# A change to a kernel

A Trainium2 kernel in raw Bass. Each change is traced through the code before it is run; then its result is given, and at the end why.

## The inputs

From the reference program:

~~~python
kernel_name = 'mk_decoder_postln_d1_seqx_r8_0a999d'
~~~

The reference program's inputs, by name, type and shape:

~~~text
x: float32 [16, 128, 256]
ctx_2048: float32 [16, 128, 256]
L0_attn_Wq: float32 [256, 2048]
L0_attn_bq: float32 [2048]
L0_attn_Wk: float32 [256, 512]
L0_attn_bk: float32 [512]
L0_attn_Wv: float32 [256, 512]
L0_attn_bv: float32 [512]
L0_attn_Wo: float32 [2048, 256]
L0_attn_bo: float32 [256]
L0_xattn_Wh: float32 [2, 128, 128]
L0_xattn_wg_w: float32 [256, 256]
L0_xattn_wo_w: float32 [256, 256]
L0_xattn_gn_gamma: float32 [256]
L0_xattn_gn_beta: float32 [256]
L0_ffn_gate_weight: float32 [64, 256]
L0_ffn_inv_mapping: int32 [8, 8]
L0_ffn_mask_up_W: float32 [8, 256, 8]
L0_ffn_gate_W: float32 [8, 176, 256]
L0_ffn_gate_qa: float32 [8, 8, 8, 256]
L0_ffn_gate_qb: float32 [8, 8, 176, 8]
L0_ffn_gate_scale: float32 [8, 176]
L0_ffn_up_W: float32 [8, 176, 256]
L0_ffn_up_qa: float32 [8, 8, 8, 256]
L0_ffn_up_qb: float32 [8, 8, 176, 8]
L0_ffn_up_scale: float32 [8, 176]
L0_ffn_down_W: float32 [8, 256, 176]
L0_ffn_down_qa: float32 [8, 8, 8, 176]
L0_ffn_down_qb: float32 [8, 8, 256, 8]
L0_ffn_down_scale: float32 [8, 256]
L0_ffn_sh_gate_W: float32 [352, 256]
L0_ffn_sh_up_W: float32 [352, 256]
L0_ffn_sh_down_W: float32 [256, 352]
~~~

## The kernel

This version passes the check below. Parts that the changes do not touch are left out, as marked.

~~~python
from contextlib import ExitStack
import concourse.bass as bass
from concourse import mybir
from concourse.alu_op_type import AluOpType as ALU
F32 = mybir.dt.float32
F32R = mybir.dt.float32r
ACT = mybir.ActivationFunctionType
AX = mybir.AxisListType
P = 128
B, S, D = 16, 128, 256
DK = D // P
H, KV, DH = 16, 4, 128
G = H // KV
PAIR = 2
TURNS = B // PAIR
TOK = PAIR * S
XH, HD = 2, 128
E, F, TOPK, I, R = 64, 8, 6, 176, 8
LN_EPS, GN_EPS = 1e-5, 1e-3
FK = E
CT = 512
CHUNKS = B * S // CT
TT = CT // P
# ... lines 24 to 27 left out
        self.hi, self.lo = hi, lo
    def __getitem__(self, at):
        return Split(self.hi[at], self.lo[at])
    def rearrange(self, *a, **k):
        return Split(self.hi.rearrange(*a, **k), self.lo.rearrange(*a, **k))
def product(pe, out, left, right, first=True, last=True, **more):
    pe.matmul(out, left.hi, right.hi, start=first, stop=False, **more)
    pe.matmul(out, left.hi, right.lo, start=False, stop=False, **more)
    return pe.matmul(out, left.lo, right.hi, start=False, stop=last, **more)
# ... lines 37 to 40 left out
    def sb(self, name, cols, dt=F32, parts=P):
        return self.ctx.enter_context(self.nc.sbuf_tensor(f"{self.stage}_{name}", [parts, cols], dt))
# ... lines 43 to 46 left out
    def sem(self, name):
        self.sems.append(self.nc.alloc_semaphore(name=f"{self.stage}_{name}"))
        return self.sems[-1]
# ... lines 50 to 54 left out
def self_attention(nc, a, r1, stats1, ident, cross_w, ctxT0):
    m = Memory(nc, "att")
    with m.ctx:
# ... lines 58 to 65 left out
        xT = m.split("xT", DK * TOK)
# ... lines 67 to 69 left out
        V = m.split("V", PAIR * KV * DH)
# ... lines 71 to 75 left out
        bias = [m.sb(f"bias{b}", G) for b in range(PAIR)]
        stats, r_now = m.sb("stats", PAIR * 6), m.sb("r_now", PAIR * D)
# ... lines 78 to 91 left out
        o_ready, o_hi, o_lo = m.sem("o_ready"), m.sem("o_hi"), m.sem("o_lo")
        acc_ready, r_ready, stats_ready, kept_ready = (
            m.sem("acc_ready"), m.sem("r_ready"), m.sem("stats_ready"), m.sem("kept_ready"))
        SCALE = float(DH) ** -0.5
# ... lines 96 to 156 left out
        def _(pool):
# ... lines 158 to 160 left out
            def split_chunk():
                n, at = waiting.pop(0)
                dst = chunks[at][1]
# ... lines 164 to 167 left out
            def normalise(g, j):
                for b in range(PAIR):
                    pool.wait_ge(share_ready, job(g, j, b))
                    p3 = probs[j % 2][b][:, :].rearrange("p (h k) -> p h k", h=G)
                    each = share[j % 2][b][:, :].rearrange("p (h o) -> p h o", o=1).to_broadcast([P, G, S])
                    pool.tensor_tensor(p3, p3, each, ALU.mult).then_inc(prob_ready, 1)
# ... lines 174 to 195 left out
        def _(pe):
# ... lines 197 to 232 left out
            def turn(g, last, weights):
# ... lines 234 to 239 left out
                def out_project(j):
# ... lines 241 to 246 left out
                    for b in range(PAIR):
                        for h in range(G):
                            mm = product(pe, acc[:, b * D:(b + 1) * D],
# ... lines 250 to 252 left out
                                         skip_group_check=True)
                    if j == KV - 1:
                        mm.then_inc(acc_ready, 1)
                for j in range(KV):
# ... lines 257 to 284 left out
                    for b in range(PAIR):
                        pe.wait_ge(pt_lo, job(g, j, b))
                        product(pe, mix[b][:, :], V[:, (b * KV + j) * DH:(b * KV + j + 1) * DH],
                                PT[b][:, :]).then_inc(o_ready, 1)
# ... lines 289 to 304 left out
        def _(act):
            def high_x(g):
                act.wait_ge(xT_in, g * 16 + 16)
                act.activation(xT.hi[:, :], xT32[:, :], ACT.Copy).then_inc(xT_hi, 1)
            high_x(0)
            def high_weights(n):
                act.wait_ge(w_in[n % 4], 16 * (n // 4 + 1))
                act.activation(chunks[n][1].hi, stage[n % 4][:, :], ACT.Copy).then_inc(w_hi, 1)
# ... lines 313 to 315 left out
            def unit_part(what, g, n):
                if what[0] == "V" or n % 2:
                    act.wait_ge(proj_ready, unit(g, n))
                if what[0] == "V":
                    ins = act.activation(V.hi[:, what[1] * 512:(what[1] + 1) * 512], proj(n)[:, :], ACT.Copy)
                elif n % 2:
                    for h in range(2):
                        dst, b = half_out(what, h)
                        ins = act.activation(dst, proj(n)[:, h * TOK:(h + 1) * TOK], ACT.Identity, bias=b)
                else:
                    return
                ins.then_inc(proj_act, 1)
            def exps(g, j, b):
                act.wait_ge(bias_ready, job(g, j, b))
                p_, m_ = probs[j % 2][b], mass[j % 2][b]
                for h in range(G):
                    c = slice(h * S, (h + 1) * S)
                    ins = act.activation(p_[:, c], score[b][:, c], ACT.Exp, bias=bias[b][:, h:h + 1],
                                         scale=SCALE, accum_out=m_[:, h:h + 1])
                ins.then_inc(exp_ready, 1)
# ... lines 336 to 341 left out
            def turn(g, last):
                n = 0
                for j in range(KV):
                    def high_p(b):
                        act.wait_ge(pt_ready, job(g, j, b))
                        act.activation(PT[b].hi[:, :], mix[b][:, :], ACT.Copy).then_inc(pt_hi, 1)
# ... lines 348 to 364 left out
                    for b in range(PAIR):
                        act.wait_ge(o_ready, job(g, j, b))
                        act.activation(OT.hi[:, :].rearrange("p (h b q) -> p h b q", h=G, b=PAIR)[:, :, b, :],
                                       mix[b][:, :].rearrange("p (h q) -> p h q", h=G), ACT.Identity,
                                       bias=bv[:, j:j + 1]).then_inc(o_hi, 1)
# ... lines 370 to 377 left out
        def _(dve):
            def low_x(g):
                dve.wait_ge(xT_hi, g + 1)
                dve.tensor_tensor(xT.lo[:, :], xT32[:, :], xT.hi[:, :].bitcast(F32), ALU.subtract).then_inc(xT_lo, 1)
            low_x(0)
            def low_weights(n):
                dst = chunks[n][1]
                dve.wait_ge(w_hi, n + 1)
                dve.tensor_tensor(dst.lo, stage[n % 4][:, :], dst.hi.bitcast(F32), ALU.subtract).then_inc(w_lo, 1)
# ... lines 387 to 389 left out
            def unit_part(what, g, n):
                if what[0] == "V":
                    dve.wait_ge(proj_act, taken(g, n, 1))
                    at = slice(what[1] * 512, (what[1] + 1) * 512)
                    ins = dve.tensor_tensor(V.lo[:, at], proj(n)[:, :], V.hi[:, at].bitcast(F32), ALU.subtract)
                elif n % 2 == 0:
                    dve.wait_ge(proj_ready, unit(g, n))
                    for h in range(2):
                        dst, b = half_out(what, h)
                        ins = dve.tensor_scalar(dst, proj(n)[:, h * TOK:(h + 1) * TOK], b, None, ALU.add)
                else:
                    return
                ins.then_inc(proj_dve, 1)
            def maxima(g, j, b):
# ... lines 404 to 407 left out
                dve.tensor_scalar(bias[b][:, :], top[b][:, :], -SCALE, None, ALU.mult).then_inc(bias_ready, 1)
            def low_p(g, j, b):
                dve.wait_ge(pt_hi, job(g, j, b))
                dve.tensor_tensor(PT[b].lo[:, :], mix[b][:, :], PT[b].hi[:, :].bitcast(F32), ALU.subtract
                                  ).then_inc(pt_lo, 1)
            def shares(g, j, b):
                dve.wait_ge(exp_ready, job(g, j, b))
                dve.reciprocal(share[j % 2][b][:, :], mass[j % 2][b][:, :]).then_inc(share_ready, 1)
# ... lines 416 to 423 left out
            def turn(g, last):
                n = 0
                for j in range(KV):
# ... lines 427 to 446 left out
                    for b in range(PAIR):
                        dve.wait_ge(o_hi, job(g, j, b))
                        o4 = lambda t: t[:, :].rearrange("p (h b q) -> p h b q", h=G, b=PAIR)[:, :, b, :]
                        dve.scalar_tensor_tensor(o4(OT.lo), mix[b][:, :].rearrange("p (h q) -> p h q", h=G), bv[:, j:j + 1],
                                                 o4(OT.hi).bitcast(F32), ALU.add, ALU.subtract).then_inc(o_lo, 1)
                if not last:
                    for what in units_of("V"):
# ... lines 454 to 456 left out
                dve.wait_ge(xb_ready, g + 1)
                dve.tensor_tensor(r_now[:, :], acc[:, :], x_tok[:, :], ALU.add).then_inc(r_ready, 1)
                dve.wait_ge(r_ready, g + 1)
                for b in range(PAIR):
                    ins = dve.bn_stats(stats[:, 6 * b:6 * b + 6], r_now[:, b * D:(b + 1) * D])
                ins.then_inc(stats_ready, 1)
                dve.tensor_scalar(r1[:, bass.ds(g * PAIR * D, PAIR * D)], r_now[:, :], 1.0, None, ALU.mult
                                  ).then_inc(kept_ready, 1)
                dve.wait_ge(stats_ready, g + 1)
                dve.tensor_scalar(stats1[:, bass.ds(g * PAIR * 6, PAIR * 6)], stats[:, :], 1.0, None, ALU.mult
                                  ).then_inc(kept_ready, 1)
                dve.wait_ge(kept_ready, 2 * g + 2)
            with dve.Fori(0, TURNS - 1) as g:
                turn(g, False)
            turn(TURNS - 1, True)
def whole(eng, xT, xT32, c):
    at = lambda t: t[:, :].rearrange("p (k t) -> p k t", k=DK)[:, :, c * CT:(c + 1) * CT]
    return eng.tensor_tensor(at(xT32), at(xT.hi).bitcast(F32), at(xT.lo).bitcast(F32), ALU.add)
def cross_attention(nc, a, r, stats, ident, W, ctxT0, xT, xT32, w32, Wroute):
# ... lines 476 to 486 stand in the diff
        V = m.sb("V", XH * B * HD)
        x1T = xT32[:, :]
# ... lines 489 to 520 stand in the diff
        mean = lambda t: mv[:, 2 * t:2 * t + 1]
        tile = lambda t: r[:, t * D:(t + 1) * D]
# ... lines 523 to 541 stand in the diff
        @block.sync
        def _(sp):
            for c in range(1, CHUNKS):
                sp.dma_start(ctxT[c][:, :].rearrange("p (h t) -> p h t", h=XH),
# ... lines 546 to 552 stand in the diff
            pool.wait_ge(route_in, 16)
# ... lines 554 to 564 stand in the diff
        @block.tensor
        def _(pe):
            def turn_tiles(u, to):
                for k in range(DK):
                    for i in range(2):
                        t = 2 * u + i
                        mm = pe.transpose(to[:, (k * 2 + i) * P:(k * 2 + i + 1) * P],
                                          r[:, t * D + k * P:t * D + (k + 1) * P], ident[:, :])
                return mm
            for h in range(XH):
                mm = pe.matmul(bank[4][:, h * HD:(h + 1) * HD], WhT[:, h * HD:(h + 1) * HD], WhT[:, h * HD:(h + 1) * HD],
                               start=True, stop=True)
            mm.then_inc(gram_ready, 1)
            for n in range(4 * CHUNKS):
                c, h = n // 4, n // 2 % 2
                if n == 0:
                    pe.wait_ge(gram_out, 1)
                if n % 4 == 0 and c:
# ... lines 583 to 585 left out
                if n % 2 == 0:
                    pe.matmul(bank[n % 4][:, :], gram[:, h * HD:(h + 1) * HD], ctxT[c][:, h * CT:(h + 1) * CT],
                              start=True, stop=True).then_inc(kv_ready, 1)
                else:
                    for b in range(CB):
                        mm = pe.matmul(bank[n % 4][:, b * HD:(b + 1) * HD], ctxT[c][:, h * CT + b * S:h * CT + (b + 1) * S],
                                       Wh[:, h * HD:(h + 1) * HD], start=True, stop=True)
                    mm.then_inc(kv_ready, 1)
            def sum_scores(u):
                pe.wait_ge(x1T_out[u % 2], u // 2 + 1)
                if u == 0:
                    pe.wait_ge(kg_out, 2 * CHUNKS)
                for b in (2 * u, 2 * u + 1):
                    for h in range(XH):
                        at = slice(h * B * S + b * S, h * B * S + (b + 1) * S)
                        mm = pe.matmul(bank[6 + h][:, 0:S], KG[:, at], x1T[:, at], start=b == 0, stop=b == B - 1)
                if u == B // 2 - 1:
                    mm.then_inc(sum_ready, 1)
            for u in range(B // 2):
                pe.wait_ge(x_ready, 2 * u + 2)
                if u >= 2:
                    pe.wait_ge(x1T_out[u % 2], u // 2)
                turn_tiles(u, bank[4 + u % 2]).then_inc(turned, 1)
                if u:
# ... lines 610 to 670 stand in the diff
        @block.scalar
# ... lines 672 to 679 stand in the diff
            for u in range(0, B // 2, 2):
# ... lines 681 to 738 stand in the diff
            def normalise(t):
                return dve.tensor_scalar(tile(t), tile(t), mean(t), rstd[:, t:t + 1], ALU.subtract, ALU.mult)
            for n in range(2 * CHUNKS):
                for t in (2 * n, 2 * n + 1):
                    normalise(t).then_inc(x_ready, 1)
                dve.wait_ge(kv_ready, 2 * n + 2)
                dve.tensor_copy(kv_to(2 * n + 1), bank[(2 * n + 1) % 4][:, :]).then_inc(v_out, 1)
            for u in range(1, B // 2, 2):
                dve.wait_ge(turned, u + 1)
                dst, src = x1T_of(u)
                dve.tensor_copy(dst, src).then_inc(x1T_out[1], 1)
            dve.wait_ge(sum_ready, 1)
            dve.wait_ge(const_in, 48)
            for h in range(XH):
                c = slice(h * S, (h + 1) * S)
                ins = dve.scalar_tensor_tensor(masked[:, c], bank[6 + h][:, 0:S], float(HD) ** -0.5, decay[:, c],
                                               ALU.mult, ALU.mult)
            ins.then_inc(masked_ready, 1)
            dve.wait_ge(masked_ready, 1)
            dve.scalar_tensor_tensor(positive[:, :], masked[:, :], -1.0, masked[:, :], ALU.mult, ALU.max
# ... lines 759 to 839 stand in the diff
D1_AT = QB_AT + GUB
D2_AT = D1_AT + D
QA_AT = D2_AT + D
DQ_AT = QA_AT + DK * P
KR = F * R
MU_AT = DQ_AT + DK * KR
WCOLS = MU_AT + D
SCOLS = GUB + D
I2 = I - P
B2 = KR + I2
GROUPS = 2
GR = F // GROUPS * F
MR = 3 * GR
def load_weights(sp, a, e, stage, scale, done):
    sp.dma_start(stage[:, :], a["expert_w"][bass.ds(e, 1), :, :].rearrange("o p n -> p (o n)")).then_inc(done, 16)
    sp.dma_start(scale[:, :], a["expert_scale"][bass.ds(e, 1), :].to_broadcast([P, SCOLS])).then_inc(done, 16)
def scale_weights(pool, stage, scale, done, before):
    qb = slice(QB_AT, QB_AT + GUB)
    pool.tensor_tensor(stage[:, qb], stage[:, qb], scale[:, 0:GUB], ALU.mult).then_inc(done, 1)
    dn = slice(D2_AT, D2_AT + D)
    pool.wait_ge(done, before + 1)
    pool.tensor_tensor(stage[0:KR, dn], stage[0:KR, dn], scale[0:KR, GUB:], ALU.mult).then_inc(done, 1)
def split_low(pool, stage, w, low_done, all_done, count):
    pool.tensor_tensor(w.lo[:, :], stage[:, :], w.hi[:, :].bitcast(F32), ALU.subtract).then_inc(low_done, 1)
    pool.wait_ge(low_done, count)
    mu = (slice(2 * GR, MR), slice(MU_AT, WCOLS))
    pool.tensor_tensor(w.hi[mu], stage[mu], w.hi[mu].bitcast(F32), ALU.subtract).then_inc(all_done, 1)
    pool.wait_ge(all_done, count)
def route_and_share(nc, a, r, ident, xT, xT32, w32, W, softT, share_of, soft_dram, stage, scale, W0):
    m = Memory(nc, "route")
    with m.ctx:
        Wr = w32[:, 0:DK * E]
        at = DK * E
# ... lines 873 to 878 left out
        EX = E + 8 - TOPK
        top1, mass, part = m.sb("top1", TT), m.sb("mass", TT), m.sb("part", TT)
# ... lines 881 to 891 left out
        gate_bank = [m.bank(f"gate{n}") for n in range(2)]
        up_bank = [m.bank(f"up{n}") for n in range(2)]
        y_bank = [m.bank(f"y{n}") for n in range(2)]
        token_bank, turned_bank = m.bank("token"), m.bank("turned")
# ... lines 896 to 911 left out
        y_ready, r_ready, x32_ready = m.sem("y_ready"), m.sem("r_ready"), m.sem("x32_ready")
        expert_in, expert_scaled, expert_hi, expert_lo, expert_ready = (
            m.sem("expert_in"), m.sem("expert_scaled"), m.sem("expert_hi"), m.sem("expert_lo"), m.sem("expert_ready"))
        wide = lambda t, n, w: t[:, :].rearrange("p (t o) -> p t o", o=1).to_broadcast([P, n, w])
# ... lines 916 to 922 left out
        def _(sp):
            sp.dma_start(inv_raw[:, :], a["inv"].rearrange("(o e) -> o e", o=1).to_broadcast([E, FK])).then_inc(small_in, 16)
# ... lines 925 to 937 left out
        def _(pool):
            whole(pool, xT, xT32, CHUNKS - 1).then_inc(x32_ready, 1)
            for c in range(CHUNKS):
# ... lines 941 to 947 left out
                for k in range(SI):
                    u = c * SI + k
                    pool.wait_ge(inner_hi, u + 1)
                    pool.tensor_tensor(innerT[c % 2][k].lo[:, :], inner[u % 2][:, :],
                                       innerT[c % 2][k].hi[:, :].bitcast(F32), ALU.subtract).then_inc(inner_lo, 1)
        @block.tensor
        def _(pe):
# ... lines 955 to 963 left out
            def shared_out(c):
                pe.wait_ge(inner_lo, SI * (c + 1))
                for i in range(2):
                    if i:
                        pe.wait_ge(softT_lo, GROUPS * (c + 1))
                    if c:
                        pe.wait_ge(r_ready, 2 * (c - 1) + i + 1)
# ... lines 971 to 975 left out
                    mm.then_inc(y_ready, 1)
            def soft_out(c, n):
                if n and c:
                    pe.wait_ge(r_ready, 2 * c)
                bank = soft_bank[n]
# ... lines 981 to 1021 left out
        def _(act):
            def shared(c, k):
# ... lines 1024 to 1031 left out
                if c >= 2:
                    act.wait_ge(y_ready, 2 * (c - 1))
                act.activation(innerT[c % 2][k].hi[:, :], inner[u % 2][:, :], ACT.Copy).then_inc(inner_hi, 1)
            def soft_high(c):
                for n in range(GROUPS):
                    act.wait_ge(soft_turned, GROUPS * c + n + 1)
                    act.activation(softT[n][0:MR, c * CT:(c + 1) * CT], soft_bank[n][0:MR, :], ACT.Copy).then_inc(softT_hi, 1)
# ... lines 1039 to 1047 left out
        def _(dve):
# ... lines 1049 to 1055 left out
            def shared(c, k):
# ... lines 1057 to 1060 left out
                dve.tensor_tensor(inner[u % 2][:, :], up_bank[u % 2][:, :], silu[u % 2][:, :], ALU.mult).then_inc(inner_ready, 1)
            def shared_out(c):
                for i in range(2):
                    t = c * TT + 2 * i
                    dve.wait_ge(y_ready, 2 * c + i + 1)
                    two = r[:, t * D:(t + 2) * D]
# ... lines 1067 to 1075 left out
            for c in range(CHUNKS):
# ... lines 1077 to 1092 left out
                for t in range(TT):
                    ins = dve.max(top8[:, t * 8:(t + 1) * 8], soft1[:, t * EX:(t + 1) * EX])
                ins.then_inc(top8_ready, 1)
                dve.wait_ge(top8_ready, n)
                for t in range(TT):
                    ins = dve.match_replace(rest[:, t * EX:(t + 1) * EX], top8[:, t * 8:(t + 1) * 8],
# ... lines 1099 to 1130 left out
                for copy in range(3):
                    to = soft2[:, :].rearrange("p (t n c) -> p n t c", t=TT * GROUPS, n=3)[:, copy]
                    ins = dve.tensor_tensor(to.rearrange("p t (f k) -> p t f k", k=F), four(e2[:, :]),
# ... lines 1134 to 1139 left out
def experts(nc, a, r, stats, xT, xT32, softT, share_of, soft_dram, stage, scale, W0):
    m = Memory(nc, "moe")
    UNITS = 2 * CHUNKS
    with m.ctx:
# ... lines 1144 to 1153 left out
        mv, var, std, rstd = m.sb("mv", B * 2), m.sb("var", B), m.sb("std", B), m.sb("rstd", B)
        shift = m.sb("shift", B)
# ... lines 1156 to 1168 left out
        y_ready, r_ready, shares_ready = m.sem("y_ready"), m.sem("r_ready"), m.sem("shares_ready")
        stats_ready, mv_ready, var_ready, std_ready, rstd_ready, shift_ready = (
            m.sem("stats_ready"), m.sem("mv_ready"), m.sem("var_ready"), m.sem("std_ready"), m.sem("rstd_ready"),
            m.sem("shift_ready"))
        even_ready, odd_ready, stored = m.sem("even_ready"), m.sem("odd_ready"), m.sem("stored")
        mv2 = mv[:, :].rearrange("p (t s) -> p t s", s=2)
        tile = lambda t: r[:, t * D:(t + 1) * D]
        tiles = lambda c: slice(c * TT, (c + 1) * TT)
        out = a["out"].rearrange("b s d -> s b d")
        NORM = (range(0, CHUNKS - 1), range(CHUNKS - 1, CHUNKS))
# ... lines 1179 to 1439 left out
            def add_output(g, u):
                e, c = u // CHUNKS % 2, u % CHUNKS
                for t in range(TT):
                    if t % 2 == 0:
                        dve.wait_ge(y_ready, 2 * count(g, u) + t // 2 + 1)
                    at = c * TT + t
                    here = r[:, at * D:(at + 1) * D]
                    dve.scalar_tensor_tensor(here, y_bank[t // 2][:, t % 2 * D:(t % 2 + 1) * D],
                                             shares[:, e * B + at:e * B + at + 1], here, ALU.mult, ALU.add
                                             ).then_inc(r_ready, 1)
            def variance(c):
                dve.wait_ge(r_ready, TT * count(LAST, CHUNKS + c + 1))
                for t in range(c * TT, (c + 1) * TT):
                    ins = dve.bn_stats(stats[:, 6 * t:6 * t + 6], tile(t))
                ins.then_inc(stats_ready, 1)
                dve.wait_ge(stats_ready, c + 1)
                for t in range(c * TT, (c + 1) * TT):
                    ins = dve.bn_aggr(mv[:, 2 * t:2 * t + 2], stats[:, 6 * t:6 * t + 6])
                ins.then_inc(mv_ready, 1)
                dve.wait_ge(mv_ready, c + 1)
                dve.tensor_scalar(var[:, tiles(c)], mv2[:, tiles(c), 1], LN_EPS, None, ALU.add).then_inc(var_ready, 1)
# ... lines 1461 to 1467 left out
            def normalise(n):
                for t in range(NORM[n][0] * TT, (NORM[n][-1] + 1) * TT, 2):
                    dve.tensor_scalar(tile(t), tile(t), mv[:, 2 * t:2 * t + 1], rstd[:, t:t + 1], ALU.subtract, ALU.mult
                                      ).then_inc(even_ready, 1)
# ... lines 1472 to 1528 left out
        stats = m.sb("stats", B * 6)
        ident = m.sb("ident", P)
# ... lines 1531 to 1534 left out
        xT, xT32 = m.split("xT", DK * B * S), m.sb("xT32", DK * B * S)
# ... lines 1536 to 1539 left out
        stage, scale = m.sb("stage", WCOLS), m.sb("scale", SCOLS)
# ... lines 1541 to 1545 left out
    at = np.arange(S, dtype=np.float32)
# ... lines 1547 to 1618 left out
~~~

## The check

Each version is built for the chip and then run in the instruction-level simulator with its race detector on. The run must end, and the outputs must be finite and agree with the reference within bounds. A version can fail by a data race, a semaphore race, a deadlock, NaN or inf, wrong values, a read of memory that it has not written, or a refusal by the build. The simulator fills memory that was never written with NaN and refuses most reads of bytes that still belong to an earlier tile. The race detector takes semaphore waits and drains, with what follows from them, as order. Queue order serves between TensorE's matmuls and transposes, except in the row-tile case below; on another engine it does not order a compute instruction's write after an earlier compute instruction's read, whatever the distance. It also counts as data races, when nothing orders them, two engines on one PSUM bank and 32-partition quadrant, reads included; two matmuls from different row tiles of one tiling mode into one bank and quadrant; and two Pool instructions in which different Q7 cores both read or both write the same 16 partitions, the cores being counted from each operand's start partition. A wait on an engine's compute instruction covers its earlier compute instructions. Most reads of SBUF or PSUM bytes last written under another tensor's name are refused, padding included.

## Change 1, to the kernel above

~~~diff
--- before.py
+++ after.py
@@ -476,11 +476,14 @@
     m = Memory(nc, "cross")
     CB = CT // S
     HH = XH * HD
+    MIX = (range(0, 2), range(2, 4), range(4, 8), range(8, 12), range(12, 16))
+    NORM = (range(0, 4), range(4, 8), range(8, 12), range(12, 14), range(14, 16))
     with m.ctx:
         Wh, WhT = W[:, 0:HH], W[:, HH:2 * HH]
         wg, wo = W[:, 2 * HH:2 * HH + DK * D], W[:, 2 * HH + DK * D:]
         gram = m.sb("gram", HH)
-        gamma, beta = m.sb("gamma", D), m.sb("beta", D)
+        gamma, beta = m.sb("gamma", DK), m.sb("beta", DK)
+        ln_eps, gn_eps = m.sb("ln_eps", 1), m.sb("gn_eps", 1)
         decay = m.sb("decay", XH * S)
         ctxT = [ctxT0] + [m.sb(f"ctxT{n}", XH * CT) for n in range(1, CHUNKS)]
         KG = m.sb("KG", XH * B * S)
@@ -489,32 +492,28 @@
         masked, positive = m.sb("masked", XH * S), m.sb("positive", XH * S)
         AT = m.sb("AT", XH * S)
         Y = [m.sb(f"Y{n}", CB * D) for n in range(2)]
-        WY = [m.sb(f"WY{n}", 2 * D) for n in range(2)]
+        YT = [m.sb(f"YT{n}", 2 * D) for n in range(2)]
         WYT = [m.sb(f"WYT{n}", 2 * D) for n in range(2)]
-        mv, var, std, rstd = m.sb("mv", B * 2), m.sb("var", B), m.sb("std", B), m.sb("rstd", B)
-        shift = m.sb("shift", B)
-        ostats, omv = m.sb("ostats", CB * 12), m.sb("omv", CB * 2)
-        ovar, ostd, orstd, oshift = m.sb("ovar", CB), m.sb("ostd", CB), m.sb("orstd", CB), m.sb("oshift", CB)
+        mv, std, rstd, shift = m.sb("mv", B * 2), m.sb("std", B), m.sb("rstd", B), m.sb("shift", B)
+        ostats, omv = m.sb("ostats", B * 12), m.sb("omv", B * 2)
+        ostd, orstd, oshift = m.sb("ostd", B), m.sb("orstd", B), m.sb("oshift", B)
         bank = [m.bank(f"bank{n}") for n in range(8)]
-        const_in, gram_ready, gram_out = m.sem("const_in"), m.sem("gram_ready"), m.sem("gram_out")
+        const_in, eps_ready, gram_ready, gram_out = (
+            m.sem("const_in"), m.sem("eps_ready"), m.sem("gram_ready"), m.sem("gram_out"))
         ctx_in = [m.sem(f"ctx_in{n}") for n in range(CHUNKS)]
         kv_ready, kg_out, v_out = m.sem("kv_ready"), m.sem("kg_out"), m.sem("v_out")
-        mv_ready, var_ready, std_ready, rstd_ready = (
-            m.sem("mv_ready"), m.sem("var_ready"), m.sem("std_ready"), m.sem("rstd_ready"))
+        mv_ready, std_ready, rstd_ready = m.sem("mv_ready"), m.sem("std_ready"), m.sem("rstd_ready")
         x_ready, turned = m.sem("x_ready"), m.sem("turned")
         x1T_out = [m.sem("x1T_by_act"), m.sem("x1T_by_dve")]
         sum_ready, masked_ready, positive_ready, at_ready = (
             m.sem("sum_ready"), m.sem("masked_ready"), m.sem("positive_ready"), m.sem("at_ready"))
-        o_ready, ostats_ready, omv_ready, ovar_ready, ostd_ready, orstd_ready, oshift_ready, y_ready = (
-            m.sem("o_ready"), m.sem("ostats_ready"), m.sem("omv_ready"), m.sem("ovar_ready"), m.sem("ostd_ready"),
-            m.sem("orstd_ready"), m.sem("oshift_ready"), m.sem("y_ready"))
-        scaled_ready, shifted_ready = m.sem("scaled_ready"), m.sem("shifted_ready")
-        scaled_dve, shifted_dve = m.sem("scaled_dve"), m.sem("shifted_dve")
-        gate_ready, wy_ready, wyt_ready = m.sem("gate_ready"), m.sem("wy_ready"), m.sem("wyt_ready")
-        wyt_out = m.sem("wyt_out")
-        out_ready, r_ready, stats_ready, shift_ready, even_ready, odd_ready = (
-            m.sem("out_ready"), m.sem("r_ready"), m.sem("stats_ready"), m.sem("shift_ready"),
-            m.sem("even_ready"), m.sem("odd_ready"))
+        o_ready, ostats_ready, omv_ready, ostd_ready, orstd_ready, oshift_ready, y_ready = (
+            m.sem("o_ready"), m.sem("ostats_ready"), m.sem("omv_ready"), m.sem("ostd_ready"), m.sem("orstd_ready"),
+            m.sem("oshift_ready"), m.sem("y_ready"))
+        gate_ready, y_turned, yt_out, wyt_out = (
+            m.sem("gate_ready"), m.sem("y_turned"), m.sem("yt_out"), m.sem("wyt_out"))
+        out_ready, r_ready, stats_ready, shift_ready, x2_ready = (
+            m.sem("out_ready"), m.sem("r_ready"), m.sem("stats_ready"), m.sem("shift_ready"), m.sem("x2_ready"))
         turned2, turned2_hi, turned2_lo = m.sem("turned2"), m.sem("turned2_hi"), m.sem("turned2_lo")
         route_in, route_hi, route_lo, whole_ready = (
             m.sem("route_in"), m.sem("route_hi"), m.sem("route_lo"), m.sem("whole_ready"))
@@ -523,19 +522,15 @@
         pairs = lambda src: src.rearrange("p (k t) -> p k t", k=DK)
         mv2 = mv[:, :].rearrange("p (t s) -> p t s", s=2)
         omv2 = omv[:, :].rearrange("p (t s) -> p t s", s=2)
+        span = lambda tiles: slice(tiles[0], tiles[-1] + 1)
         def kv_to(n):
             c, h = n // 4, n // 2 % 2
             if n % 2 == 0:
                 return KG[:, h * B * S + c * CT:h * B * S + (c + 1) * CT]
             return V[:, (h * B + c * CB) * HD:(h * B + (c + 1) * CB) * HD]
-        def affine(eng, c, half, scaled, shifted, n):
-            Y3 = Y[c % 2][:, half * 2 * D:(half + 1) * 2 * D].rearrange("p (b d) -> p b d", b=2)
-            both = lambda t: t[:, :].rearrange("p (o d) -> p o d", o=1).to_broadcast([P, 2, D])
-            eng.tensor_tensor(Y3, Y3, both(gamma), ALU.mult).then_inc(scaled, 1)
-            eng.wait_ge(scaled, n)
-            eng.tensor_tensor(Y3, Y3, both(beta), ALU.add).then_inc(shifted, 1)
-        def mix_bank(c):
-            return bank[6:8] if c == 1 else bank[0:2]
+        def mix_of(t, h=0, n=1):
+            at = h * 2 * HD + t % 2 * HD
+            return bank[(6 if t // CB == 1 else 0) + t // 2 % 2][:, at:at + n * HD]
         def x1T_of(u):
             return pairs(x1T)[:, :, 2 * u * P:(2 * u + 2) * P], pairs(bank[4 + u % 2][:, :])
         block = m.ctx.enter_context(nc.Block())
@@ -546,7 +541,8 @@
                              a["ctxT"][:, :, c * CT:(c + 1) * CT]).then_inc(ctx_in[c], 16)
             sp.dma_start(decay[:, :], a["decay"]).then_inc(const_in, 16)
             for dst, src in ((gamma, a["gamma"]), (beta, a["beta"])):
-                sp.dma_start(dst[:, :], src.rearrange("(o d) -> o d", o=1).to_broadcast([P, D])).then_inc(const_in, 16)
+                sp.dma_start(dst[:, :], src.rearrange("(k p) -> p k", k=DK), allow_slow_non_contiguous=True
+                             ).then_inc(const_in, 16)
             sp.dma_start(w32[:, :], a["route_w"]).then_inc(route_in, 16)
         @block.gpsimd
         def _(pool):
@@ -554,11 +550,6 @@
             pool.tensor_copy(Wroute.hi[:, :], w32[:, :]).then_inc(route_hi, 1)
             pool.wait_ge(route_hi, 1)
             pool.tensor_tensor(Wroute.lo[:, :], w32[:, :], Wroute.hi[:, :].bitcast(F32), ALU.subtract).then_inc(route_lo, 1)
-            pool.wait_ge(const_in, 48)
-            for c in range(CHUNKS):
-                pool.wait_ge(y_ready, c + 1)
-                for half in range(2 if c else 1):
-                    affine(pool, c, half, scaled_ready, shifted_ready, max(2 * c + half, 1))
             for c in range(CHUNKS - 1):
                 pool.wait_ge(turned2_lo, 2 * c + 2)
                 whole(pool, xT, xT32, c).then_inc(whole_ready, 1)
@@ -610,61 +601,70 @@
                     sum_scores(u - 1)
             sum_scores(B // 2 - 1)
             def mix_values(c):
-                if c >= 2:
-                    pe.wait_ge(y_ready, 2 * c - 3)
-                elif c == 0:
+                if c == 0:
                     pe.wait_ge(v_out, 2 * CHUNKS)
-                for h in range(XH):
-                    mm = pe.matmul(mix_bank(c)[h][:, :], AT[:, h * S:(h + 1) * S],
-                                   V[:, (h * B + c * CB) * HD:(h * B + (c + 1) * CB) * HD], start=True, stop=True)
-                mm.then_inc(o_ready, 1)
-            def gates(c, halves=(0, 1)):
-                for i in halves:
+                for i in range(2):
+                    t = c * CB + 2 * i
+                    if c >= 2:
+                        pe.wait_ge(y_ready, 4 * (c - 2) + i + 1)
+                    for h in range(XH):
+                        mm = pe.matmul(mix_of(t, h, 2), AT[:, h * S:(h + 1) * S],
+                                       V[:, (h * B + t) * HD:(h * B + t + 2) * HD], start=h == 0, stop=True,
+                                       skip_group_check=True)
+                    mm.then_inc(o_ready, 1)
+            def gates(c):
+                for i in range(2):
                     if c:
-                        pe.wait_ge(wy_ready, 2 * (c - 1) + i + 1)
-                    for j in range(2):
-                        b = c * CB + 2 * i + j
+                        pe.wait_ge(wyt_out, 2 * (c - 1) + i + 1)
+                    for n in range(DK):
                         for k in range(DK):
-                            mm = pe.matmul(bank[2 + i][:, j * D:(j + 1) * D], x1T[:, (k * B + b) * S:(k * B + b + 1) * S],
-                                           wg[:, k * D:(k + 1) * D], start=k == 0, stop=k == DK - 1)
+                            at = k * B * S + (c * CB + 2 * i) * S
+                            mm = pe.matmul(bank[2 + i][:, n * 2 * P:(n + 1) * 2 * P],
+                                           wg[:, k * D + n * P:k * D + (n + 1) * P], x1T[:, at:at + 2 * S],
+                                           start=n == 0 and k == 0, stop=k == DK - 1, skip_group_check=True)
                     mm.then_inc(gate_ready, 1)
+            def turn_mix(c):
+                for i in range(2):
+                    pe.wait_ge(y_ready, 2 * c + i + 1)
+                    if c >= 2:
+                        pe.wait_ge(turned2_lo, 2 * (c - 2) + i + 1)
+                    for k in range(DK):
+                        for j in range(2):
+                            at = (2 * i + j) * D + k * P
+                            mm = pe.transpose(bank[4 + i][:, (2 * k + j) * P:(2 * k + j + 1) * P], Y[c % 2][:, at:at + P],
+                                              ident[:, :])
+                    mm.then_inc(y_turned, 1)
             def turn_x2(c):
                 for i in range(2):
                     u = 2 * c + i
-                    pe.wait_ge(even_ready, u + 1)
-                    pe.wait_ge(odd_ready, u + 1)
+                    pe.wait_ge(x2_ready, 2 * u + 2)
+                    pe.wait_ge(yt_out, min(2 * (c + 1) + i + 1, 2 * CHUNKS))
                     turn_tiles(u, bank[4 + i]).then_inc(turned2, 1)
-            gates(0, (0,))
-            pe.wait_ge(at_ready, 1)
-            mix_values(0)
-            gates(0, (1,))
-            mix_values(1)
-            mix_values(2)
-            for c in range(CHUNKS):
+            def outputs(c):
                 for i in range(2):
-                    pe.wait_ge(wy_ready, 2 * c + i + 1)
-                    if c >= 2:
-                        pe.wait_ge(turned2_lo, 2 * (c - 2) + i + 1)
-                    for j in range(4):
-                        mm = pe.transpose(bank[4 + i][:, j * P:(j + 1) * P], WY[i][:, j * P:(j + 1) * P], ident[:, :])
-                    mm.then_inc(wyt_ready, 1)
-                if c and c < CHUNKS - 2:
-                    mix_values(c + 2)
-                if c < CHUNKS - 1:
-                    gates(c + 1)
-                pe.wait_ge(wyt_out, 2 * c + 2)
-                if c:
-                    turn_x2(c - 1)
-                for i in range(2):
+                    pe.wait_ge(wyt_out, 2 * c + i + 1)
                     if c:
                         pe.wait_ge(r_ready, 2 * (c - 1) + i + 1)
                     else:
-                        pe.wait_ge(y_ready, 2)
+                        pe.wait_ge(y_ready, 2 + i + 1)
                     for j in range(2):
                         for k in range(DK):
-                            mm = pe.matmul(bank[6 + i][:, j * D:(j + 1) * D], WYT[i][:, (2 * j + k) * P:(2 * j + k + 1) * P],
+                            mm = pe.matmul(bank[6 + i][:, j * D:(j + 1) * D], WYT[i][:, (2 * k + j) * P:(2 * k + j + 1) * P],
                                            wo[:, k * D:(k + 1) * D], start=k == 0, stop=k == DK - 1)
                     mm.then_inc(out_ready, 1)
+            pe.wait_ge(at_ready, 1)
+            mix_values(0)
+            mix_values(1)
+            gates(0)
+            for c in range(CHUNKS):
+                turn_mix(c)
+                if c < CHUNKS - 2:
+                    mix_values(c + 2)
+                if c:
+                    turn_x2(c - 1)
+                outputs(c)
+                if c < CHUNKS - 1:
+                    gates(c + 1)
             for i in range(2):
                 pe.wait_ge(turned2_lo, 2 * (CHUNKS - 2) + i + 1)
             turn_x2(CHUNKS - 1)
@@ -672,8 +672,9 @@
         def _(act):
             act.wait_ge(gram_ready, 1)
             act.activation(gram[:, :], bank[4][:, 0:HH], ACT.Copy).then_inc(gram_out, 1)
-            act.wait_ge(var_ready, 1)
-            act.activation(std[:, :], var[:, :], ACT.Sqrt).then_inc(std_ready, 1)
+            act.wait_ge(eps_ready, 2)
+            act.wait_ge(mv_ready, 1)
+            act.activation(std[:, :], mv2[:, :, 1], ACT.Sqrt, bias=ln_eps[:, 0:1]).then_inc(std_ready, 1)
             for n in range(0, 4 * CHUNKS, 2):
                 act.wait_ge(kv_ready, n + 1)
                 act.activation(kv_to(n), bank[n % 4][:, :], ACT.Copy).then_inc(kg_out, 1)
@@ -681,58 +682,73 @@
                 act.wait_ge(turned, u + 1)
                 dst, src = x1T_of(u)
                 act.activation(dst, src, ACT.Copy).then_inc(x1T_out[0], 1)
-            def normalise_mix(c):
-                act.wait_ge(ovar_ready, c + 1)
-                act.activation(ostd[:, :], ovar[:, :], ACT.Sqrt).then_inc(ostd_ready, 1)
-                act.wait_ge(oshift_ready, c + 1)
+            def normalise_mix(n):
+                c = MIX[n][0] // CB
+                act.wait_ge(omv_ready, n + 1)
+                act.activation(ostd[:, span(MIX[n])], omv2[:, span(MIX[n]), 1], ACT.Sqrt, bias=gn_eps[:, 0:1]
+                               ).then_inc(ostd_ready, 1)
+                act.wait_ge(oshift_ready, n + 1)
                 if c >= 2:
-                    act.wait_ge(wy_ready, 2 * (c - 1))
-                for b in range(CB):
+                    act.wait_ge(y_turned, 2 * (c - 1))
+                for t in MIX[n]:
+                    b = t % CB
                     for h in range(XH):
                         ins = act.activation(Y[c % 2][:, b * D + h * HD:b * D + (h + 1) * HD],
-                                             mix_bank(c)[h][:, b * HD:(b + 1) * HD],
-                                             ACT.Identity, bias=oshift[:, b:b + 1], scale=orstd[:, b:b + 1])
-                ins.then_inc(y_ready, 1)
-            def normalise_x2(c):
-                act.wait_ge(shift_ready, c + 1)
-                for t in (c * CB + 1, c * CB + 3):
+                                             mix_of(t, h),
+                                             ACT.Identity, bias=oshift[:, t:t + 1], scale=orstd[:, t:t + 1])
+                    if t % 2:
+                        ins.then_inc(y_ready, 1)
+            def affine(c):
+                if c == 0:
+                    act.wait_ge(const_in, 48)
+                for i in range(2):
+                    act.wait_ge(y_turned, 2 * c + i + 1)
+                    if c:
+                        act.wait_ge(wyt_out, 2 * (c - 1) + i + 1)
+                    for k in range(DK):
+                        at = slice(k * 2 * P, (k + 1) * 2 * P)
+                        ins = act.activation(YT[i][:, at], bank[4 + i][:, at], ACT.Identity, bias=beta[:, k:k + 1],
+                                             scale=gamma[:, k:k + 1])
+                    ins.then_inc(yt_out, 1)
+            def deviation(n):
+                act.wait_ge(mv_ready, n + 2)
+                act.activation(std[:, span(NORM[n])], mv2[:, span(NORM[n]), 1], ACT.Sqrt, bias=ln_eps[:, 0:1]
+                               ).then_inc(std_ready, 1)
+            def normalise_x2(n):
+                act.wait_ge(shift_ready, n + 1)
+                for t in NORM[n]:
                     act.activation(tile(t), tile(t), ACT.Identity, bias=shift[:, t:t + 1], scale=rstd[:, t:t + 1]
-                                   ).then_inc(odd_ready, 1)
-            def high_x2(c):
-                for i in range(2):
-                    u = 2 * c + i
-                    act.wait_ge(turned2, u + 1)
-                    act.activation(pairs(xT.hi[:, :])[:, :, 2 * u * P:(2 * u + 2) * P], pairs(bank[4 + i][:, :]), ACT.Copy
-                                   ).then_inc(turned2_hi, 1)
-            def deviation(c):
-                act.wait_ge(var_ready, c + 2)
-                act.activation(std[:, c * CB:(c + 1) * CB], var[:, c * CB:(c + 1) * CB], ACT.Sqrt).then_inc(std_ready, 1)
-            normalise_mix(0)
-            normalise_mix(1)
+                                   ).then_inc(x2_ready, 1)
+            def high_x2(u):
+                act.wait_ge(turned2, u + 1)
+                act.activation(pairs(xT.hi[:, :])[:, :, 2 * u * P:(2 * u + 2) * P], pairs(bank[4 + u % 2][:, :]), ACT.Copy
+                               ).then_inc(turned2_hi, 1)
+            for n in range(3):
+                normalise_mix(n)
             for c in range(CHUNKS):
-                for i in range(2):
-                    act.wait_ge(wyt_ready, 2 * c + i + 1)
-                    act.activation(WYT[i][:, :], bank[4 + i][:, :], ACT.Copy).then_inc(wyt_out, 1)
                 if c:
                     deviation(c - 1)
                     normalise_x2(c - 1)
+                affine(c)
+                if c:
+                    for i in range(2):
+                        high_x2(2 * (c - 1) + i)
                 if c < CHUNKS - 2:
-                    normalise_mix(c + 2)
-                if c:
-                    high_x2(c - 1)
-            deviation(CHUNKS - 1)
-            normalise_x2(CHUNKS - 1)
-            high_x2(CHUNKS - 1)
+                    normalise_mix(c + 3)
+            for n in (CHUNKS - 1, CHUNKS):
+                deviation(n)
+                normalise_x2(n)
+            for i in range(2):
+                high_x2(2 * (CHUNKS - 1) + i)
         @block.vector
         def _(dve):
-            def variance(tiles, n):
+            def moments(tiles, n):
                 for t in tiles:
                     ins = dve.bn_aggr(mv[:, 2 * t:2 * t + 2], stats[:, 6 * t:6 * t + 6])
                 ins.then_inc(mv_ready, 1)
-                dve.wait_ge(mv_ready, n)
-                at = slice(tiles[0], tiles[-1] + 1)
-                dve.tensor_scalar(var[:, at], mv2[:, at, 1], LN_EPS, None, ALU.add).then_inc(var_ready, 1)
-            variance(range(B), 1)
+            dve.memset(ln_eps[:, :], LN_EPS).then_inc(eps_ready, 1)
+            dve.memset(gn_eps[:, :], GN_EPS).then_inc(eps_ready, 1)
+            moments(range(B), 0)
             dve.wait_ge(std_ready, 1)
             dve.reciprocal(rstd[:, :], std[:, :]).then_inc(rstd_ready, 1)
             dve.wait_ge(rstd_ready, 1)
@@ -759,81 +775,78 @@
                                      ).then_inc(positive_ready, 1)
             dve.wait_ge(positive_ready, 1)
             dve.tensor_scalar(AT[:, :], positive[:, :], 1.0, None, ALU.max).then_inc(at_ready, 1)
-            def mix_factors(c):
-                dve.wait_ge(o_ready, c + 1)
-                if c:
-                    dve.wait_ge(y_ready, c)
-                for b in range(CB):
+            def mix_factors(n):
+                tiles = MIX[n]
+                for t in tiles:
+                    if t % 2 == 0:
+                        dve.wait_ge(o_ready, t // 2 + 1)
                     for h in range(XH):
-                        ins = dve.bn_stats(ostats[:, b * 12 + h * 6:b * 12 + h * 6 + 6], mix_bank(c)[h][:, b * HD:(b + 1) * HD])
+                        ins = dve.bn_stats(ostats[:, t * 12 + h * 6:t * 12 + h * 6 + 6], mix_of(t, h))
                 ins.then_inc(ostats_ready, 1)
-                dve.wait_ge(ostats_ready, c + 1)
-                for b in range(CB):
-                    ins = dve.bn_aggr(omv[:, 2 * b:2 * b + 2], ostats[:, 12 * b:12 * b + 12])
+                dve.wait_ge(ostats_ready, n + 1)
+                for t in tiles:
+                    ins = dve.bn_aggr(omv[:, 2 * t:2 * t + 2], ostats[:, 12 * t:12 * t + 12])
                 ins.then_inc(omv_ready, 1)
-                dve.wait_ge(omv_ready, c + 1)
-                dve.tensor_scalar(ovar[:, :], omv2[:, :, 1], GN_EPS, None, ALU.add).then_inc(ovar_ready, 1)
-                dve.wait_ge(ostd_ready, c + 1)
-                dve.reciprocal(orstd[:, :], ostd[:, :]).then_inc(orstd_ready, 1)
-                dve.wait_ge(orstd_ready, c + 1)
-                dve.scalar_tensor_tensor(oshift[:, :], omv2[:, :, 0], -1.0, orstd[:, :], ALU.mult, ALU.mult
+                at = span(tiles)
+                dve.wait_ge(ostd_ready, n + 1)
+                dve.reciprocal(orstd[:, at], ostd[:, at]).then_inc(orstd_ready, 1)
+                dve.wait_ge(orstd_ready, n + 1)
+                dve.scalar_tensor_tensor(oshift[:, at], omv2[:, at, 0], -1.0, orstd[:, at], ALU.mult, ALU.mult
                                          ).then_inc(oshift_ready, 1)
             def gate_mix(c):
                 for i in range(2):
-                    if c or i == 0:
-                        dve.wait_ge(shifted_ready, max(2 * c + i, 1))
-                    else:
-                        dve.wait_ge(shifted_dve, 1)
                     dve.wait_ge(gate_ready, 2 * c + i + 1)
+                    dve.wait_ge(yt_out, 2 * c + i + 1)
                     if c:
-                        dve.wait_ge(wyt_ready, 2 * (c - 1) + i + 1)
-                    dve.scalar_tensor_tensor(WY[i][:, :], bank[2 + i][:, :], 0.0, Y[c % 2][:, i * 2 * D:(i + 1) * 2 * D],
-                                             ALU.max, ALU.mult).then_inc(wy_ready, 1)
-            def add_output(c):
-                for i in range(2):
-                    t = c * CB + 2 * i
-                    two = r[:, t * D:(t + 2) * D]
-                    dve.wait_ge(out_ready, 2 * c + i + 1)
-                    dve.tensor_tensor(two, bank[6 + i][:, :], two, ALU.add).then_inc(r_ready, 1)
-                    dve.wait_ge(r_ready, 2 * c + i + 1)
-                    for j in range(2):
-                        ins = dve.bn_stats(stats[:, 6 * (t + j):6 * (t + j) + 6], tile(t + j))
-                    ins.then_inc(stats_ready, 1)
-                dve.wait_ge(stats_ready, 2 * c + 2)
-                variance(range(c * CB, (c + 1) * CB), c + 2)
-            def normalise_x2(c):
-                at = slice(c * CB, (c + 1) * CB)
-                dve.wait_ge(std_ready, c + 2)
+                        dve.wait_ge(out_ready, 2 * (c - 1) + i + 1)
+                    dve.scalar_tensor_tensor(WYT[i][:, :], bank[2 + i][:, :], 0.0, YT[i][:, :], ALU.max, ALU.mult
+                                             ).then_inc(wyt_out, 1)
+            def add_output(u):
+                t = 2 * u
+                two = r[:, t * D:(t + 2) * D]
+                dve.wait_ge(out_ready, u + 1)
+                dve.tensor_tensor(two, bank[6 + u % 2][:, :], two, ALU.add).then_inc(r_ready, 1)
+                dve.wait_ge(r_ready, u + 1)
+                for j in range(2):
+                    ins = dve.bn_stats(stats[:, 6 * (t + j):6 * (t + j) + 6], tile(t + j))
+                ins.then_inc(stats_ready, 1)
+            def variance(n):
+                dve.wait_ge(stats_ready, (NORM[n][-1] + 1) // 2)
+                moments(NORM[n], n)
+            def factors_x2(n):
+                at = span(NORM[n])
+                dve.wait_ge(std_ready, n + 2)
                 dve.reciprocal(rstd[:, at], std[:, at]).then_inc(rstd_ready, 1)
-                dve.wait_ge(rstd_ready, c + 2)
+                dve.wait_ge(rstd_ready, n + 2)
                 dve.scalar_tensor_tensor(shift[:, at], mv2[:, at, 0], -1.0, rstd[:, at], ALU.mult, ALU.mult
                                          ).then_inc(shift_ready, 1)
-                for t in (c * CB, c * CB + 2):
-                    normalise(t).then_inc(even_ready, 1)
-            def split_x2(c):
-                for i in range(2):
-                    u = 2 * c + i
-                    dve.wait_ge(turned2_hi, u + 1)
-                    to = lambda part: pairs(part[:, :])[:, :, 2 * u * P:(2 * u + 2) * P]
-                    dve.tensor_tensor(to(xT.lo), pairs(bank[4 + i][:, :]), to(xT.hi).bitcast(F32), ALU.subtract
-                                      ).then_inc(turned2_lo, 1)
-            mix_factors(0)
-            dve.wait_ge(y_ready, 1)
-            affine(dve, 0, 1, scaled_dve, shifted_dve, 1)
-            mix_factors(1)
-            gate_mix(0)
+            def split_x2(u):
+                dve.wait_ge(turned2_hi, u + 1)
+                to = lambda part: pairs(part[:, :])[:, :, 2 * u * P:(2 * u + 2) * P]
+                dve.tensor_tensor(to(xT.lo), pairs(bank[4 + u % 2][:, :]), to(xT.hi).bitcast(F32), ALU.subtract
+                                  ).then_inc(turned2_lo, 1)
+            for n in range(3):
+                mix_factors(n)
             for c in range(CHUNKS):
                 if c:
-                    normalise_x2(c - 1)
+                    factors_x2(c - 1)
+                gate_mix(c)
+                if c:
+                    for i in range(2):
+                        split_x2(2 * (c - 1) + i)
                 if c < CHUNKS - 2:
-                    mix_factors(c + 2)
+                    mix_factors(c + 3)
+                add_output(2 * c)
+                if c == CHUNKS - 1:
+                    variance(c)
+                add_output(2 * c + 1)
                 if c < CHUNKS - 1:
-                    gate_mix(c + 1)
-                if c:
-                    split_x2(c - 1)
-                add_output(c)
-            normalise_x2(CHUNKS - 1)
-            split_x2(CHUNKS - 1)
+                    variance(c)
+            factors_x2(CHUNKS - 1)
+            variance(CHUNKS)
+            factors_x2(CHUNKS)
+            for i in range(2):
+                split_x2(2 * (CHUNKS - 1) + i)
 GUB = 3 * P
 GU_AT = 0
 QB_AT = GU_AT + DK * GUB
~~~

### Trace

1. Hunks in order.
 - Declarations: MIX and NORM ranges; gamma and beta become [P, 2]; new `ln_eps`, `gn_eps`; WY becomes YT; `ostats`, `omv`, `ostd`, `orstd`, `oshift` grow to all 16 tiles; `var`, `ovar` go; semaphores are renamed.
 - Helpers: `span`; `mix_of` replaces `mix_bank`; `affine(eng…)` goes.
 - sync: gamma and beta load as "(k p) -> p k". gpsimd: affine loop removed.
 - tensor: `mix_values` per pair, `gates` transposed, `turn_mix`, `turn_x2`, `outputs`, new loop.
 - scalar: Sqrt takes epsilon as bias; `normalise_mix(n)`, `affine(c)`, `deviation`, `normalise_x2` on all tiles, `high_x2(u)`.
 - vector: memsets, `moments`, `mix_factors(n)`, `gate_mix`, `add_output(u)`, `variance`, `factors_x2`, `split_x2(u)`.

2. Space and constants. `ostats` grows by 576 bytes and the other per-tile factors by little; gamma and beta shrink by 2032 bytes in all, and `var`, `ovar` go. No pressure. `gamma[:, k]` on partition p is feature k*128+p; Y column h*HD+d with HD=128 has the same numbering. Three DMAs add 48 to `const_in`; `affine(0)` does `act.wait_ge(const_in, 48)` before reading. The two-column load is one element per descriptor, slow but not out of bounds. The keyword `allow_slow_non_contiguous` is builder-side, and nothing printed contradicts it.

3. Epsilons. Does ScalarE read them unwritten? VectorE memsets both with `eps_ready`, and ScalarE waits for 2 before the first Sqrt. A [P,1] pointer bias is a normal operand. With the `var` step gone, does `normalise` still see ordered `mv`? ScalarE waits `mv_ready` 1, raises `std_ready`, VectorE waits `std_ready` 1, then `rstd_ready` 1. Ordered transitively.

4. Mix banks. `mix_of(t,h)`: chunk 0 in banks 0,1; chunk 1 in 6,7; chunks 2,3 in 0,1; columns h*256+(t%2)*128. A pair writes h=0 to 0..255 and h=1 to 256..511. Does h=1 with `start=h == 0` false add stale data? The Trainium skill's PSUM page says a `first_mm` clears the whole bank's bits, and a later matmul without it overwrites where bits are clear. So h=1 overwrites correctly.
 First use: banks 0 and 1 held kv results; `kg_out` 8 was awaited in `sum_scores(0)` and `v_out` 8 in `mix_values(0)`. Banks 6 and 7 held scores; `at_ready` follows VectorE's read of them.
 Reuse: c=2 waits `y_ready` 1 and 2, which are pairs 0 and 1; c=3 waits 5 and 6, pairs 4 and 5, the chunk 2 occupants. Right, since `y_ready` now rises once per pair.

5. VectorE and ScalarE on one mix bank. `mix_factors(0)` reads bank 0, then ScalarE reads it only after `oshift_ready` 1. n=1 is bank 1, n=2 is 6 and 7, n=3 and n=4 are 0 and 1. `mix_factors(3)` waits `o_ready` 5 and 6, which PE raises only after ScalarE's `y_ready` 1 and 2. No overlap. The per-tile factor slices are disjoint, so no write follows an unfinished read.

6. Gates. Bank 2+i column n*256+j*128+token is wg[k, block n] transposed times x1T. Accumulation: n=0,k=0 starts; k=1 adds; n=1,k=0 finds cleared bits and overwrites; k=1 adds. c=0 needs banks 2,3 free: covered by `kg_out` 8 and `v_out` 8. For c=1 it waits `wyt_out` 1, 2, VectorE's reads of the banks. All x1T copies were awaited in `sum_scores(6)` and `(7)`.

7. Layout agreement. `turn_mix` writes block (2k+j) from Y tile 2i+j, features k. `affine` scales columns k*256..+256 with gamma[:, k]. WYT multiplies the gate at n*256+j*128, the same block 2n+j. `outputs` takes lhsT block 2*k+j with wo rows k into j*D. Consistent. Each j group there finishes before the next start clears the bank's bits.

8. Banks 4,5. `turn_mix(0)` follows the x1T reads. Does `turn_mix(1)` overwrite bank 4 before `affine(0)` has read it? It has only `y_ready` 3, 4, but PE passed `outputs(0)`, waiting `wyt_out` 1, 2, and VectorE raised those after `yt_out` 1, 2. Closed. `turn_x2(0)` waits `yt_out` 3, 4, so `affine(1)` has read. `turn_mix(2)` waits `turned2_lo` 1, 2; `turn_mix(3)` waits 3, 4. The last `turn_x2(3)` waits `turned2_lo` 5, 6 and `yt_out` min(9,8)=8. `split_x2` waits `turned2_hi`, so VectorE and ScalarE take turns.

9. Y, YT, WYT reuse. Y[0] for chunk 2: `y_turned` 2; Y[1] for chunk 3: `y_turned` 4. YT[i] at c=1: `wyt_out` i+1. WYT[i] at c=1: `out_ready` i+1. `outputs` banks 6,7: c=0 waits `y_ready` 3, 4, chunk 1's reads by ScalarE (VectorE's precede); c≥1 waits `r_ready` 2(c-1)+i+1.

10. Second normalisation. `variance(0)` waits `stats_ready` 2, `variance(3)` 7, `variance(4)` 8. `mv_ready` reaches n+2, matching `deviation`. `std_ready` n+2 and `shift_ready` n+1 match as well. Old readers of mv, rstd and r (first `normalise`) precede `x_ready`, which PE awaited before work whose `out_ready` VectorE awaits. `stats` is rewritten after `mv_ready` and `std_ready`. ScalarE normalises tiles in order, so `x2_ready` 2u+2 covers both tiles of u, 14 and 16 at the end. VectorE's r writes and bn_stats reads precede `shift_ready`.

11. Cyclic waiting? Trip c=0: PE turns mix (y 1,2), mixes chunk 2, then `outputs(0)`; ScalarE `affine(0)` then `normalise_mix(3)`; VectorE `gate_mix(0)`, `mix_factors(3)` with `o_ready` 5, 6 already coming, then `add_output(0)`. Trip c=1: `mix_values(3)` needs y 5, 6 from ScalarE's trip 0; `turn_x2(0)` needs ScalarE's normalise and affine, both before `high_x2`; VectorE `split_x2` then `mix_factors(4)` with `o_ready` 7, 8; `outputs(1)` needs `wyt_out` 3, 4, already passed. Last: `variance(3)` runs after `add_output(6)`, ScalarE `deviation(3)`, `factors_x2(3)`, `variance(4)`. All advance.

12. Pool. With affine removed, `whole(c)` still waits `turned2_lo` 2c+2. It overwrites x1T of chunk c, last read by `gates(c)`, which PE issued before `turn_x2(c)`; the chain through `turned2` closes it.

13. Forecast: no fault was found. The riskiest access is `turn_mix(1)` writing banks 4,5 without its own wait on `affine(0)`; `pe.wait_ge(wyt_out, 2 * c + i + 1)` in `outputs(0)` closes it. The residual doubt is the builder's view of the DMA keyword. A pass is expected.

Verdict before the run: it passes the check (chance of passing: 84 in 100).

### Result

The version passed the check. It also gave the right result on a Trainium2 chip.

## Why change 1 passed

A near version failed with a data race:

~~~text
PsumBankConflict: PSUM bank conflict (core 0): Activation READ(cross_bank0) and the earlier DVE READ(cross_bank0) both use PSUM bank 0, partitions 0-31, and nothing orders them: the earlier instruction is DVE instruction #532 and engine Activation is only synchronized with DVE instructions through #529.
Prior Instruction I-2599 : DVE BNStats out=[dt.float32@cross_ostats_set+36:[[192, 128], [1, 6]]] in=[dt.float32@cross_bank0_set+384:[[512, 128], [1, 128]]] 
[cut]
~~~

From that version to this one (the hunks that bear on the fault; one other is left out):

~~~diff
--- before.py
+++ after.py
@@ -529,6 +529,7 @@
                 return KG[:, h * B * S + c * CT:h * B * S + (c + 1) * CT]
             return V[:, (h * B + c * CB) * HD:(h * B + (c + 1) * CB) * HD]
-        def mix_bank(c):
-            return bank[6:8] if c == 1 else bank[0:2]
+        def mix_of(t, h=0, n=1):
+            at = h * 2 * HD + t % 2 * HD
+            return bank[(6 if t // CB == 1 else 0) + t // 2 % 2][:, at:at + n * HD]
         def x1T_of(u):
             return pairs(x1T)[:, :, 2 * u * P:(2 * u + 2) * P], pairs(bank[4 + u % 2][:, :])
@@ -601,12 +602,15 @@
             sum_scores(B // 2 - 1)
             def mix_values(c):
-                if c >= 2:
-                    pe.wait_ge(y_ready, 2 * (2 * c - 3))
-                elif c == 0:
+                if c == 0:
                     pe.wait_ge(v_out, 2 * CHUNKS)
-                for h in range(XH):
-                    mm = pe.matmul(mix_bank(c)[h][:, :], AT[:, h * S:(h + 1) * S],
-                                   V[:, (h * B + c * CB) * HD:(h * B + (c + 1) * CB) * HD], start=True, stop=True)
-                mm.then_inc(o_ready, 1)
+                for i in range(2):
+                    t = c * CB + 2 * i
+                    if c >= 2:
+                        pe.wait_ge(y_ready, 4 * (c - 2) + i + 1)
+                    for h in range(XH):
+                        mm = pe.matmul(mix_of(t, h, 2), AT[:, h * S:(h + 1) * S],
+                                       V[:, (h * B + t) * HD:(h * B + t + 2) * HD], start=h == 0, stop=True,
+                                       skip_group_check=True)
+                    mm.then_inc(o_ready, 1)
             def gates(c):
                 for i in range(2):
@@ -691,5 +695,5 @@
                     for h in range(XH):
                         ins = act.activation(Y[c % 2][:, b * D + h * HD:b * D + (h + 1) * HD],
-                                             mix_bank(c)[h][:, b * HD:(b + 1) * HD],
+                                             mix_of(t, h),
                                              ACT.Identity, bias=oshift[:, t:t + 1], scale=orstd[:, t:t + 1])
                     if t % 2:
@@ -773,10 +777,10 @@
             dve.tensor_scalar(AT[:, :], positive[:, :], 1.0, None, ALU.max).then_inc(at_ready, 1)
             def mix_factors(n):
-                tiles, c = MIX[n], MIX[n][0] // CB
-                dve.wait_ge(o_ready, c + 1)
+                tiles = MIX[n]
                 for t in tiles:
+                    if t % 2 == 0:
+                        dve.wait_ge(o_ready, t // 2 + 1)
                     for h in range(XH):
-                        ins = dve.bn_stats(ostats[:, t * 12 + h * 6:t * 12 + h * 6 + 6],
-                                           mix_bank(c)[h][:, t % CB * HD:(t % CB + 1) * HD])
+                        ins = dve.bn_stats(ostats[:, t * 12 + h * 6:t * 12 + h * 6 + 6], mix_of(t, h))
                 ins.then_inc(ostats_ready, 1)
                 dve.wait_ge(ostats_ready, n + 1)
~~~

The place most likely to break is the split of the first mix chunk into `range(0, 2)` and `range(2, 4)`. ScalarE normalises tiles 0 and 1 while VectorE already takes statistics of tiles 2 and 3. What keeps them apart is `return bank[(6 if t // CB == 1 else 0) + t // 2 % 2][:, at:at + n * HD]`: tiles 0 and 1 sit in bank 0, tiles 2 and 3 in bank 1, so each MIX part owns whole banks.

In the near version `mix_bank(c)[h]` chose the bank by head, so every tile of chunk 0 lay in both banks 0 and 1. The message shows VectorE's BNStats at `cross_ostats_set+36` and `cross_bank0_set+384`: 36 = 3*12, tile 3, head 0, column 3*128. ScalarE was synchronized only through #529, while the read was #532. ScalarE's read of bank 0, likely for tile 0 or 1 after `oshift_ready` 1, had no order against it.

The rule is in the message, the check and the PSUM page alike: two engines on one bank and quadrant must be ordered, reads included.

Two heads now share a bank, which `start=h == 0` serves: head 1 finds cleared bits and overwrites. `mix_values` waits per pair, `4 * (c - 2) + i + 1`.

The trace in hindsight. The forecast was right. Step 5 decided it: bank 0 for n=0, bank 1 for n=1, 6 and 7 for n=2; step 4 supplied the map. Step 2's "gamma and beta shrink by 2032 bytes in all" stands: each goes from 256 to 2 fp32 columns, 254*4 = 1016 bytes per partition, and two of them give 2032. Recounted, `ostats` grows from 48 to 192 columns, 576 bytes, also as stated. Step 13 ranked `turn_mix(1)` above the bank split, though step 5 had closed the split. Step 2 left the DMA keyword to the builder; the pass settles that it is accepted.

To carry over. When a change splits work over PSUM results so that one engine reads an early part while another reads a later part, check that no bank and quadrant holds both parts, reads included.
